# A change to a kernel

A Trainium2 kernel in raw Bass. Each change is traced through the code before it is run; then its result is given, and at the end why.

## The inputs

From the reference program:

~~~python
kernel_name = 'mk_adj_preln_d2_adj_256_a7e1ba'
~~~

The reference program's inputs, by name, type and shape:

~~~text
x: float32 [8, 2048, 256]
adj: int32 [2048, 2048]
L0_gnn_Wq: float32 [256, 256]
L0_gnn_bq: float32 [256]
L0_gnn_Wk: float32 [256, 256]
L0_gnn_bk: float32 [256]
L0_gnn_Wv: float32 [256, 256]
L0_gnn_bv: float32 [256]
L0_gnn_Wo: float32 [256, 256]
L0_gnn_bo: float32 [256]
L0_gnn_gamma: float32 [256]
L0_gnn_beta: float32 [256]
L1_gnn_W: float32 [256, 256]
L1_gnn_a: float32 [128]
~~~

## The kernel

This version passes the check below. Parts that the changes do not touch are left out, as marked.

~~~python
import math
import concourse.bass as bass
from concourse import mybir
from contextlib import ExitStack
ALU = mybir.AluOpType
ACT = mybir.ActivationFunctionType
AX_X = mybir.AxisListType.X
F32 = mybir.dt.float32
F16 = mybir.dt.float16
I32 = mybir.dt.int32
U8 = mybir.dt.uint8
RMAX = bass.bass_isa.ReduceOp.max
P = 128
IW = 512
CHUNK = 256
CLIP = 10.0
EPS = 1e-5
ALPHA = 0.2
BEHIND = 2
LAG = 2
EBUF = 8
def spread(ap, n):
    p, m = ap.shape
    return ap.rearrange("p (a m) -> p a m", a=1).broadcast_to([p, n, m])
def layer0(nc, x, adjT, wqT, bq, wkT, bk, wvT, bv, bv_cols, woT, bo, gamma, beta, x1):
    B, N, F = x.shape
    NT = N // P
    KT = F // P
    D = F // 4
    PAIRS = F // (2 * D)
    IB = N // IW
    NCH = N // CHUNK
    JC = CHUNK // P
    assert PAIRS == KT == 2 and 2 * D == P and JC == 2 and NT % EBUF == 0
    LO, HI = math.exp(-CLIP), math.exp(CLIP)
    G_TR, G_V, G_QK, G_WO = KT * NT // 4, NT // 2, 2 * IB, NT // 2
    G_FIRST = G_TR + G_QK + G_V
    G_B = G_QK + G_QK + G_V
    J_B = G_WO + G_TR
    T_IB, T_PR, T_B = NT, IB * NT, PAIRS * IB * NT
    C_IB, C_PR, C_B = NCH, IB * NCH, PAIRS * IB * NCH
    CUT_FIRST, CUT_OTHER = (set(), {1, 3, 5, 7, 9, 11, 13}), {3, 11}
    ADD_FIRST, ADD_OTHER = ({NCH - 1}, {NCH - 1}), set(range(NCH)) - {1, 5}
    assert all(NT - 1 not in s for s in (*CUT_FIRST, CUT_OTHER))
    assert all(NCH - 1 in s for s in (*ADD_FIRST, ADD_OTHER)) and BEHIND <= JC
    def cuts_of(pr, ib):
        return CUT_FIRST[pr] if isinstance(ib, int) and ib == 0 else CUT_OTHER
    def adds_of(pr, ib):
        return ADD_FIRST[pr] if isinstance(ib, int) and ib == 0 else ADD_OTHER
    def count(b, pr, ib, first, other, upto):
        pair = [len(first[k]) + (IB - 1) * len(other) for k in range(PAIRS)]
        base = b * sum(pair) + sum(pair[:pr])
        if isinstance(ib, int) and ib == 0:
            return base + len([t for t in first[pr] if t <= upto])
        before = ib * len(other) + len([t for t in other if t <= upto])
        more = len(first[pr]) - len(other)
        return base + before + more
    def cuts(b, pr, ib, jt):
        return count(b, pr, ib, CUT_FIRST, CUT_OTHER, jt)
    def cuts_scalar(b, pr, ib, jt):
        return count(b, pr, ib, [set(range(NT)) - s for s in CUT_FIRST], set(range(NT)) - CUT_OTHER, jt)
    def adds(b, pr, ib, c):
        return count(b, pr, ib, ADD_FIRST, ADD_OTHER, c)
    S_K, S_Q = 8 * 16, 4 * 16
    with ExitStack() as ctx_:
        def sb(name, shape, dt):
            return ctx_.enter_context(nc.sbuf_tensor(name, shape, dt))
        def sem(name):
            return ctx_.enter_context(nc.semaphore(name))
# ... lines 70 to 74 left out
        v = sb("a_v", [P, NT, F], F32)
        ctxT = sb("a_ctxT", [P, PAIRS, N], F32)
        q_st = sb("a_q_st", [P, 2, N], F16)
        kh_st = sb("a_kh_st", [P, 2, N], F16)
        kl_st = sb("a_kl_st", [P, 2, N], F16)
        e = sb("a_e", [P, EBUF, 2, IW], F32)
        q_hi, q_lo, k_hi, k_lo = (e[:, EBUF // 2 + i, :, :].rearrange("p a n -> p (a n)").bitcast(F16)
                                  for i in range(4))
        wq, wk = sb("a_wq", [P, KT, F], F32), sb("a_wk", [P, KT, F], F32)
        wv, wo = sb("a_wv", [P, KT, F], F32), sb("a_wo", [P, KT, F], F32)
        bq_c, bk_c = sb("a_bq", [P, PAIRS], F32), sb("a_bk", [P, PAIRS], F32)
        bv_r, bo_r = sb("a_bv", [P, F], F32), sb("a_bo", [P, F], F32)
        gamma_r, beta_r = sb("a_gamma", [P, F], F32), sb("a_beta", [P, F], F32)
        both = sb("a_both", [P, 2, 2, IW], F32)
        h_sum = sb("a_h_sum", [P, KT, NCH], F32)
        v_sum = sb("a_v_sum", [P, PAIRS, NCH], F32)
        bv_c, bv_lo = sb("a_bv_c", [P, PAIRS], F32), sb("a_bv_lo", [P, PAIRS], F32)
        consts = sb("a_consts", [P, 3], F32)
        minus_lo, lo_sum, half_neg = (consts[:, i:i + 1] for i in range(3))
# ... lines 94 to 101 left out
        sc = ctx_.enter_context(nc.psum_tensor("a_sc", [P, 4, IW], F32))
        num = ctx_.enter_context(nc.psum_tensor("a_num", [P, 2, IW], F32))
        den = ctx_.enter_context(nc.psum_tensor("a_den", [P, IW], F32))
        pj = ctx_.enter_context(nc.psum_tensor("a_pj", [P, IW], F32))
        weights_in = sem("a_weights_in")
        adj_in = [sem("a_adj_in0"), sem("a_adj_in1")]
        mask_built = sem("a_mask_built")
        const_ready = sem("a_const_ready")
        x_in = sem("a_x_in")
        xr_in = sem("a_xr_in")
        x1_stored = sem("a_x1_stored")
        stats_made = sem("a_stats_made")
        waited = sem("a_waited")
        mv_ready = sem("a_mv_ready")
        pool_step = sem("a_pool_step")
        rstd_ready = sem("a_rstd_ready")
        shift_ready = sem("a_shift_ready")
        kept = sem("a_kept")
        h_ready = sem("a_h_ready")
        o_ready = sem("a_o_ready")
        bias_added = sem("a_bias_added")
        group_ready = sem("a_group_ready")
        group_free = sem("a_group_free")
        behind_ready = sem("a_behind_ready")
        behind_free = sem("a_behind_free")
        hi_ready = sem("a_hi_ready")
        k_stacked, q_stacked = sem("a_k_stacked"), sem("a_q_stacked")
        scores_ready = sem("a_scores_ready")
        exp_ready = sem("a_exp_ready")
        cut = sem("a_cut")
        cut_here = sem("a_cut_here")
        p_ready = sem("a_p_ready")
        both_ready = sem("a_both_ready")
        den_made = sem("a_den_made")
        h_summed = sem("a_h_summed")
        v_sum_ready = sem("a_v_sum_ready")
        v_sum_made = sem("a_v_sum_made")
        bv_scaled = sem("a_bv_scaled")
        p_used = sem("a_p_used")
        ln_ready = sem("a_ln_ready")
        inverse_ready = sem("a_inverse_ready")
        chunk_free = sem("a_chunk_free")
        ctx_added = sem("a_ctx_added")
        ctx_done = sem("a_ctx_done")
        post_step = sem("a_post_step")
        out_ready = sem("a_out_ready")
        block = ctx_.enter_context(nc.Block())
        def stage(t):
            return e[:, 2 * (t % 2):2 * (t % 2) + 2, :, :].rearrange("p a b n -> p (a b n)").bitcast(I32)
        def rows_of(dram, b):
            return dram[bass.ds(b, 1), :, :].rearrange("a (t p) f -> p (a t) f", p=P)
        def g_qk1(b):
            return b * G_B + G_FIRST
        def g_qk_next(b):
            return b * G_B + G_FIRST + G_QK
        def g_v_next(b):
            return b * G_B + G_FIRST + G_QK + G_QK
        def j_wo(b):
            return b * J_B - G_WO
        def j_tr(b, first):
            return 0 if first else b * J_B
        @block.sync
        def _(sp):
            sp.dma_start(h[:], rows_of(x, 0)).then_inc(x_in, 16)
            for w, src in ((wq, wqT), (wk, wkT), (wv, wvT), (wo, woT)):
                sp.dma_start(w[:], src.rearrange("(k p) n -> p k n", p=P)).then_inc(weights_in, 16)
            for c, src in ((bq_c, bq), (bk_c, bk), (bv_c, bv_cols)):
                sp.dma_start(c[:], src).then_inc(weights_in, 16)
            for r, src in ((bv_r, bv), (bo_r, bo), (gamma_r, gamma), (beta_r, beta)):
                sp.dma_start(r[:], src.rearrange("(a n) -> a n", a=1).broadcast_to([P, F])).then_inc(weights_in, 16)
            for t in range(NT):
                if t >= 2:
                    sp.wait_ge(mask_built, t - 1)
                sp.dma_start(stage(t), adjT[t * P:(t + 1) * P, :]).then_inc(adj_in[t % 2], 16)
            def stack(g):
                sp.wait_ge(group_free, g + 4 + IB)
                for hd in range(2):
                    mine = slice(hd * D, (hd + 1) * D)
                    for dst, src in ((kh_st, k_hi), (kl_st, k_lo)):
                        sp.dma_start(dst[0:D, hd, :], src[mine, :]).then_inc(k_stacked, 16)
                        sp.dma_start(dst[D:P, hd, :], src[mine, :]).then_inc(k_stacked, 16)
                sp.wait_ge(group_free, g + 4 + 2 * IB)
                for hd in range(2):
                    mine = slice(hd * D, (hd + 1) * D)
                    sp.dma_start(q_st[0:D, hd, :], q_hi[mine, :]).then_inc(q_stacked, 16)
                    sp.dma_start(q_st[D:P, hd, :], q_lo[mine, :]).then_inc(q_stacked, 16)
            def store(b):
                sp.wait_ge(out_ready, b + 1)
                sp.sem_inc(waited, 1)
                sp.dma_start(rows_of(x1, b), o[:]).then_inc(x1_stored, 16)
            def batch(b, first, nxt):
                if nxt:
                    if first:
                        sp.wait_ge(group_free, G_TR + 4)
                    else:
                        sp.wait_ge(behind_free, j_wo(b) + 1)
                        sp.sem_inc(waited, 1)
                    sp.dma_start(h[:], rows_of(x, b + 1)).then_inc(x_in, 16)
                if not first:
                    store(b - 1)
                sp.dma_start(xr[:], rows_of(x, b)).then_inc(xr_in, 16)
                stack(g_qk1(b))
                if nxt:
                    stack(g_qk_next(b))
            sp.sem_inc(x1_stored, 16)
            stack(G_TR)
            batch(0, True, True)
            with sp.Fori(1, B - 1) as b:
                batch(b, False, True)
            batch(B - 1, False, False)
# ... lines 212 to 230 left out
            def batch(b, first, nxt):
                if not first:
                    make_rstd(2 * b, rstd_o)
                if nxt:
                    make_rstd(2 * b + 1, rstd_x)
                pool.wait_ge(o_ready, (b + 1) * NT)
                nc.gpsimd.tensor_tensor(o[:], o[:], spread(bo_r[:], NT), ALU.add).then_inc(bias_added, 1)
                nc.gpsimd.tensor_tensor(xr[:], xr[:], spread(beta_r[:], NT), ALU.add).then_inc(bias_added, 1)
# ... lines 239 to 245 left out
        def _(act):
            nc.scalar.preload_act_table_set("natural_log_exp_and_others")
            act.sem_inc(ln_ready, 1)
            def make_h(t):
                nc.scalar.activation(h[:, t, :], h[:, t, :], ACT.Relu, bias=shift_x[:, t:t + 1],
                                     scale=rstd_x[:, t:t + 1]).then_inc(h_ready, 1)
            def make_o(t):
                nc.scalar.activation(o[:, t, :], xr[:, t, :], ACT.Relu, bias=shift_r[:, t:t + 1],
                                     scale=rstd_r[:, t:t + 1]).then_inc(o_ready, 1)
            def high_halves(first, pr):
                for g in range(G_QK):
                    to, bias = ((k_hi, bk_c), (q_hi, bq_c))[g // IB]
                    act.wait_ge(group_ready, first + g + 1)
                    nc.scalar.activation(to[:, (g % IB) * IW:(g % IB + 1) * IW], sc[:, g % 4, :], ACT.Identity,
                                         bias=bias[:, pr:pr + 1]).then_inc(hi_ready, 1)
            def invert(done):
                act.wait_ge(den_made, done + 3)
                act.wait_ge(ctx_added, done + 1)
                nc.scalar.activation(part[:], den[:], ACT.Ln, bias=lo_sum).then_inc(ln_ready, 1)
                act.wait_ge(ln_ready, done + 2)
                nc.scalar.activation(part[:], part[:], ACT.Exp, scale=-1.0).then_inc(inverse_ready, 1)
            def cut_low(at, jt):
                slot = e[:, jt % EBUF, :, :]
                act.wait_ge(exp_ready, at + 1)
                nc.scalar.activation(slot, slot, ACT.Relu, bias=minus_lo).then_inc(cut, 1)
            def scale_v_sums(b):
                act.wait_ge(v_sum_ready, b + 1)
                for pr in range(PAIRS):
                    last = nc.scalar.activation(v_sum[:, pr, :], den[:, pr * NCH:(pr + 1) * NCH], ACT.Identity,
                                                bias=bv_lo[:, pr:pr + 1], scale=LO)
                last.then_inc(v_sum_made, 1)
            def attend(b, pr, nxt):
                t0, c0 = b * T_B + pr * T_PR, b * C_B + pr * C_PR
                def block_of(ib, first):
                    for jt in range(NT):
                        at = t0 + ib * T_IB + jt
                        act.wait_ge(scores_ready, at + 1)
                        act.wait_ge(p_used, at + (2 if jt % JC == 0 else 1))
                        nc.scalar.activation(e[:, jt % EBUF, :, :], sc[:, 2 * (jt % 2):2 * (jt % 2) + 2, :],
                                             ACT.Exp, scale=float(D) ** -0.5).then_inc(exp_ready, 1)
                        if not (first and jt == 0) and jt - 1 not in cuts_of(pr, ib):
                            cut_low(at - 1, (jt - 1) % NT)
                        if first and pr == 1:
                            if nxt:
                                make_h(jt)
                            make_o(jt)
                        if jt % JC == 0 and not (first and jt < LAG * JC):
                            invert(c0 + ib * C_IB + jt // JC - LAG)
                if pr == 1:
                    act.wait_ge(xr_in, 16 * b + 16)
                    act.wait_ge(kept, b + 1)
                    if nxt:
                        act.wait_ge(shift_ready, b + 2)
                block_of(0, True)
                with act.Fori(1, IB) as ib:
                    block_of(ib, False)
                cut_low(t0 + T_PR - 1, NT - 1)
                for c in range(LAG):
                    invert(c0 + C_PR - LAG + c)
            def batch(b, nxt):
                attend(b, 0, nxt)
                high_halves(g_qk1(b), 1)
                act.wait_ge(x1_stored, 16 * b + 16)
                attend(b, 1, nxt)
                if nxt:
                    high_halves(g_qk_next(b), 0)
                    scale_v_sums(b + 1)
            act.wait_ge(shift_ready, 1)
            for t in range(NT):
                make_h(t)
            act.wait_ge(weights_in, 176)
            high_halves(G_TR, 0)
            act.wait_ge(const_ready, 4)
            act.wait_ge(bv_scaled, 1)
            scale_v_sums(0)
            act.wait_ge(mask_built, NT)
            with act.Fori(0, B - 1) as b:
                batch(b, True)
            batch(B - 1, False)
        @block.vector
        def _(dve):
            dve.sem_inc(group_free, 4)
            dve.sem_inc(chunk_free, 2)
            dve.sem_inc(ctx_added, 1)
            dve.sem_inc(behind_free, 1)
            def stats_of(src, t):
                nc.vector.bn_stats(stats[:, t, :], src[:, t, :]).then_inc(stats_made, 1)
            def aggregate(k):
                dve.wait_ge(stats_made, (k + 1) * NT)
                dve.sem_inc(waited, 1)
# ... lines 336 to 338 left out
            def make_shift(k):
                dve.wait_ge(rstd_ready, k + 1)
                nc.vector.scalar_tensor_tensor(shift_x[:], mv[:, :, 0], -1.0, rstd_x[:], ALU.mult,
                                               ALU.mult).then_inc(shift_ready, 1)
            def keep():
                nc.vector.tensor_copy(rstd_r[:], rstd_x[:])
                nc.vector.tensor_copy(shift_r[:], shift_x[:]).then_inc(kept, 1)
            def move_hT(first):
                for g in range(G_TR):
                    dve.wait_ge(group_ready, first + g + 1)
                    nc.vector.tensor_copy(hT[:, g % KT, (g // KT) * IW:(g // KT + 1) * IW],
                                          sc[:, g % 4, :]).then_inc(group_free, 1)
            def low_half(first, g, pr, halves):
                hi, lo, bias = ((k_hi, k_lo, bk_c), (q_hi, q_lo, bq_c))[g // IB]
                cols = slice((g % IB) * IW, (g % IB + 1) * IW)
                dve.wait_ge(hi_ready, halves + g + 1)
                nc.vector.scalar_tensor_tensor(lo[:, cols], sc[:, g % 4, :], bias[:, pr:pr + 1],
                                               hi[:, cols], ALU.add, ALU.subtract).then_inc(group_free, 1)
            def move_v(first, g):
                dve.wait_ge(group_ready, first + g + 1)
                nc.vector.tensor_tensor(v[:, 2 * g:2 * g + 2, :], sc[:, g % 4, :].rearrange("p (a f) -> p a f", a=2),
                                        spread(bv_r[:], 2), ALU.add).then_inc(group_free, 1)
            def sum_h():
                nc.vector.reduce_sum(h_sum[:], hT[:].rearrange("p k (c n) -> p k c n", c=NCH),
                                     axis=AX_X).then_inc(h_summed, 1)
            def weigh(b, pr, at, ib, jt):
                slot = e[:, jt % EBUF, :, :]
                if jt in cuts_of(pr, ib):
                    dve.wait_ge(exp_ready, at + 1)
                    nc.vector.tensor_scalar(slot, slot, LO, 0.0, ALU.subtract, ALU.max).then_inc(cut_here, 1)
                    dve.wait_ge(cut_here, cuts(b, pr, ib, jt))
                else:
                    dve.wait_ge(cut, cuts_scalar(b, pr, ib, jt))
                nc.vector.scalar_tensor_tensor(slot, slot, HI - LO, spread(mask[:, jt, bass.ds(ib * IW, IW)], 2),
                                               ALU.min, ALU.mult).then_inc(p_ready, 1)
            def add_tiles(at, done, jt):
                dve.wait_ge(p_ready, at + 1)
                dve.wait_ge(den_made, done + 1)
                nc.vector.tensor_tensor(both[:, (jt // JC) % 2, :, :], e[:, (jt - 1) % EBUF, :, :], e[:, jt % EBUF, :, :],
                                        ALU.add).then_inc(both_ready, 1)
            def normalise(done, pr, c, cols, fresh):
                dve.wait_ge(p_used, EBUF + JC * (done + 1))
                dve.wait_ge(inverse_ready, done + 1)
                nc.vector.scalar_tensor_tensor(part[:], num[:, c % 2, :], v_sum[:, pr, c:c + 1],
                                               part[:], ALU.add, ALU.mult).then_inc(chunk_free, 1)
                dve.wait_ge(chunk_free, done + 3)
                if fresh:
                    nc.vector.tensor_copy(cols, part[:]).then_inc(ctx_added, 1)
                else:
                    nc.vector.tensor_tensor(cols, cols, part[:], ALU.add).then_inc(ctx_added, 1)
            def add_context(b, g, j):
                dve.wait_ge(behind_ready, j + 1)
                rows = o[:, 2 * g:2 * g + 2, :]
                nc.vector.tensor_tensor(rows, pj[:].rearrange("p (a f) -> p a f", a=2), rows,
                                        ALU.add).then_inc(behind_free, 1)
            def stats_of_o(g, j):
                dve.wait_ge(behind_free, j + 2)
                stats_of(o, 2 * g)
                stats_of(o, 2 * g + 1)
            def move_hT_group(g, j):
                dve.wait_ge(behind_ready, j + 1)
                nc.vector.tensor_copy(hT[:, g % KT, (g // KT) * IW:(g // KT + 1) * IW], pj[:]).then_inc(behind_free, 1)
            def centre(t):
                nc.vector.scalar_tensor_tensor(o[:, t, :], o[:, t, :], mv[:, t, 0:1], gamma_r[:], ALU.subtract,
                                               ALU.mult).then_inc(post_step, 1)
            def finish(b, t):
                dve.wait_ge(post_step, b * NT + t + 1)
                return nc.vector.scalar_tensor_tensor(o[:, t, :], o[:, t, :], rstd_o[:, t:t + 1], xr[:, t, :],
                                                      ALU.mult, ALU.add)
            def attend(b, pr, first_b, nxt):
                t0, c0 = b * T_B + pr * T_PR, b * C_B + pr * C_PR
                end_last = pr == 0 and not first_b
                def block_of(ib, first, last):
                    for jt in range(NT):
                        if jt % JC == 0 and not (first and jt < LAG * JC):
                            c = jt // JC - LAG
                            cols = ctxT[:, pr, bass.ds((ib if c >= 0 else ib - 1) * IW, IW)]
                            normalise(c0 + ib * C_IB + c, pr, c % NCH, cols, c == 0)
                        weigh(b, pr, t0 + ib * T_IB + jt, ib, jt)
                        if jt % JC == JC - 1 and jt // JC in adds_of(pr, ib):
                            add_tiles(t0 + ib * T_IB + jt, c0 + ib * C_IB + jt // JC, jt)
                        if first and end_last:
                            if jt == 0:
                                dve.wait_ge(bias_added, 2 * b)
                            if jt < G_WO:
                                add_context(b - 1, jt, j_wo(b) + jt)
                            if 1 <= jt <= G_WO:
                                stats_of_o(jt - 1, j_wo(b) + jt - 1)
                            if jt == G_WO + 1:
                                aggregate(2 * b)
                            if jt == G_WO + 2:
                                dve.wait_ge(mv_ready, 2 * b + 1)
                            if jt >= G_WO + 2:
                                for t in range(3 * (jt - G_WO - 2), min(3 * (jt - G_WO - 1), NT)):
                                    centre(t)
                        if last and pr == 0 and nxt:
                            if jt == 0:
                                dve.wait_ge(x_in, 16 * b + 32)
                            stats_of(h, jt)
                        if last and pr == 1 and nxt and jt < G_TR:
                            move_hT_group(jt, j_tr(b, first_b) + jt)
                block_of(0, True, False)
                if end_last:
                    dve.wait_ge(rstd_ready, 2 * b + 1)
                    for t in range(NT):
                        last = finish(b - 1, t)
                    last.then_inc(out_ready, 1)
                with dve.Fori(1, IB - 1) as ib:
                    block_of(ib, False, False)
                block_of(IB - 1, False, True)
                if pr == 0 and nxt:
                    aggregate(2 * b + 1)
                for c in range(NCH - LAG, NCH):
                    normalise(c0 + C_PR - NCH + c, pr, c, ctxT[:, pr, N - IW:N], False)
                if pr == 0 and nxt:
                    make_shift(2 * b + 1)
            def batch(b, first, nxt):
                dve.wait_ge(v_sum_made, b + 1)
                attend(b, 0, first, nxt)
                for g in range(G_QK):
                    low_half(g_qk1(b), g, 1, (2 * b + 1) * G_QK)
                attend(b, 1, first, nxt)
                nc.vector.drain().then_inc(ctx_done, 1)
                if nxt:
                    keep()
                    for g in range(G_QK):
                        low_half(g_qk_next(b), g, 0, (2 * b + 2) * G_QK)
                    dve.wait_ge(behind_free, j_wo(b + 1) + 1)
                    sum_h()
                    for g in range(G_V):
                        move_v(g_v_next(b), g)
                else:
                    dve.wait_ge(bias_added, 2 * b + 2)
                    for g in range(G_WO):
                        add_context(b, g, j_wo(b + 1) - G_TR + g)
                        stats_of_o(g, j_wo(b + 1) - G_TR + g)
                    aggregate(2 * b + 1)
                    dve.wait_ge(mv_ready, 2 * b + 2)
                    for t in range(NT):
                        centre(t)
                    dve.wait_ge(rstd_ready, 2 * b + 2)
                    for t in range(NT):
                        last = finish(b, t)
                    last.then_inc(out_ready, 1)
# ... lines 483 to 493 left out
            move_hT(0)
            for g in range(G_QK):
                low_half(G_TR, g, 0, 0)
            nc.vector.tensor_scalar(bv_lo[:], bv_c[:], CHUNK * LO, None, ALU.mult).then_inc(bv_scaled, 1)
            dve.wait_ge(group_free, G_TR + 4)
            sum_h()
            for g in range(G_V):
                move_v(G_TR + G_QK, g)
            batch(0, True, True)
            with dve.Fori(1, B - 1) as b:
                batch(b, False, True)
            batch(B - 1, False, False)
        @block.tensor
        def _(pe):
            pe.wait_ge(const_ready, 4)
            pe.sem_inc(p_used, EBUF)
            pe.sem_inc(den_made, 2)
            def group(g):
                pe.wait_ge(group_free, g + 1)
            def transpose_h(first, tiles):
                for g in range(G_TR):
                    group(first + g)
                    pe.wait_ge(h_ready, tiles + 4 * (g // KT) + 4)
                    for k in range(4):
                        t = 4 * (g // KT) + k
                        last = nc.tensor.transpose(sc[:, g % 4, k * P:(k + 1) * P],
                                                   h[:, t, (g % KT) * P:(g % KT + 1) * P], ident[:])
                    last.then_inc(group_ready, 1)
            def project_qk(first, pr):
                for g in range(G_QK):
                    group(first + g)
                    w = (wk, wq)[g // IB]
                    for kt in range(KT):
                        last = nc.tensor.matmul(sc[:, g % 4, :], w[:, kt, pr * P:(pr + 1) * P],
                                                hT[:, kt, (g % IB) * IW:(g % IB + 1) * IW],
                                                start=(kt == 0), stop=(kt == KT - 1))
                    last.then_inc(group_ready, 1)
            def project_v(first):
                for g in range(G_V):
                    group(first + g)
                    for k in range(2):
                        t = 2 * g + k
                        for kt in range(KT):
                            last = nc.tensor.matmul(sc[:, g % 4, k * F:(k + 1) * F], hT[:, kt, t * P:(t + 1) * P],
                                                    wv[:, kt, :], start=(kt == 0), stop=(kt == KT - 1))
                    last.then_inc(group_ready, 1)
            def project_context(g, j):
                pe.wait_ge(behind_free, j + 1)
                for k in range(2):
                    t = 2 * g + k
                    for pr in range(PAIRS):
                        last = nc.tensor.matmul(pj[:, k * F:(k + 1) * F], ctxT[:, pr, t * P:(t + 1) * P],
                                                wo[:, pr, :], start=(pr == 0), stop=(pr == PAIRS - 1))
                last.then_inc(behind_ready, 1)
            def transpose_next(g, j):
                pe.wait_ge(behind_free, j + 1)
                for k in range(4):
                    last = nc.tensor.transpose(pj[:, k * P:(k + 1) * P],
                                               h[:, 4 * (g // KT) + k, (g % KT) * P:(g % KT + 1) * P], ident[:])
                last.then_inc(behind_ready, 1)
            def score(ib, jt):
                rows = slice(jt * P, (jt + 1) * P)
                for hd in range(2):
                    out = sc[:, 2 * (jt % 2) + hd, :]
                    q = q_st[:, hd, bass.ds(ib * IW, IW)]
                    nc.tensor.matmul(out, kh_st[:, hd, rows], q, start=True, stop=False)
                    last = nc.tensor.matmul(out, kl_st[:, hd, rows], q, start=False, stop=True)
                last.then_inc(scores_ready, 1)
            def sum_v(b):
                pe.wait_ge(h_summed, b + 1)
                for pr in range(PAIRS):
                    for kt in range(KT):
                        last = nc.tensor.matmul(den[:, pr * NCH:(pr + 1) * NCH], wv[:, kt, pr * P:(pr + 1) * P],
                                                h_sum[:, kt, :], start=(kt == 0), stop=(kt == KT - 1))
                last.then_inc(v_sum_ready, 1)
            def apply(at, done, jt, pr, inc):
                c = (jt // JC) % 2
                if jt % JC == 0:
                    pe.wait_ge(chunk_free, done + 1)
                pe.wait_ge(p_ready, at + 1)
                for hd in range(2):
                    last = nc.tensor.matmul(num[hd * D:(hd + 1) * D, c, :],
                                            v[:, jt, pr * P + hd * D:pr * P + (hd + 1) * D],
                                            e[:, jt % EBUF, hd, :], start=(jt % JC == 0), stop=(jt % JC == JC - 1))
                if inc:
                    last.then_inc(p_used, inc)
            def sum_added(done, c, added):
                pe.wait_ge(both_ready, added)
                pe.wait_ge(ln_ready, done + 1)
                for hd in range(2):
                    last = nc.tensor.matmul(den[hd * D:(hd + 1) * D, :], ones[:], both[:, c % 2, hd, :],
                                            start=True, stop=True)
                last.then_inc(den_made, 1)
            def sum_tiles(at, done, jt):
                pe.wait_ge(p_ready, at + 1)
                pe.wait_ge(ln_ready, done + 1)
                for k in range(JC):
                    for hd in range(2):
                        last = nc.tensor.matmul(den[hd * D:(hd + 1) * D, :], ones[:],
                                                e[:, (jt - 1 + k) % EBUF, hd, :], start=(k == 0), stop=(k == JC - 1))
                last.then_inc(den_made, 1)
            def attend(b, pr, first_b, nxt):
                t0, c0 = b * T_B + pr * T_PR, b * C_B + pr * C_PR
                pe.wait_ge(k_stacked, (b * PAIRS + pr + 1) * S_K)
                pe.wait_ge(q_stacked, (b * PAIRS + pr + 1) * S_Q)
                score(0, 0)
                score(0, 1)
                if pr == 0:
                    pe.wait_ge(v_sum_made, b + 1)
                def follow(ib, jt):
                    at, chunk = t0 + ib * T_IB + jt, c0 + ib * C_IB + jt // JC
                    c = (jt // JC) % NCH
                    added = jt < 0 or c in adds_of(pr, ib)
                    if jt % JC == JC - 1:
                        if added:
                            sum_added(chunk, c, adds(b, pr, ib, jt // JC))
                        else:
                            sum_tiles(at, chunk, jt % NT)
                    apply(at, chunk, jt % NT, pr, 1 if added else (2 if jt % JC == JC - 1 else 0))
                def block_of(ib, first, last):
                    for jt in range(NT):
                        if jt + 2 < NT or not last:
                            pe.wait_ge(exp_ready, t0 + ib * T_IB + jt + 1)
                            score(ib + (jt + 2) // NT, (jt + 2) % NT)
                        if not (first and jt < BEHIND):
                            follow(ib, jt - BEHIND)
                        if first and pr == 0 and not first_b and jt < G_WO:
                            project_context(jt, j_wo(b) + jt)
                        if last and pr == 1 and nxt and jt < G_TR:
                            if jt == 0:
                                pe.wait_ge(h_ready, (b + 2) * NT)
                            transpose_next(jt, j_tr(b, first_b) + jt)
                block_of(0, True, False)
                with pe.Fori(1, IB - 1) as ib:
                    block_of(ib, False, False)
                block_of(IB - 1, False, True)
                for k in range(BEHIND):
                    follow(IB, k - BEHIND)
            def batch(b, first, nxt):
                pe.wait_ge(group_free, g_qk1(b) + 4)
                attend(b, 0, first, nxt)
                project_qk(g_qk1(b), 1)
                pe.wait_ge(group_free, g_qk1(b) + G_QK + 4)
                attend(b, 1, first, nxt)
                if nxt:
                    pe.wait_ge(behind_free, j_wo(b + 1) + 1)
                    project_qk(g_qk_next(b), 0)
                    project_v(g_v_next(b))
                    sum_v(b + 1)
                pe.wait_ge(ctx_done, b + 1)
                if not nxt:
                    for g in range(G_WO):
                        project_context(g, j_wo(b + 1) - G_TR + g)
            transpose_h(0, 0)
            pe.wait_ge(weights_in, 176)
            pe.wait_ge(group_free, G_TR + 4)
            project_qk(G_TR, 0)
            project_v(G_TR + G_QK)
            sum_v(0)
            batch(0, True, True)
            with pe.Fori(1, B - 1) as b:
                batch(b, False, True)
            batch(B - 1, False, False)
def layer1(nc, x1, adjT, w, a, s_dram, out):
    B, N, F = x1.shape
    NT, KT, D = N // P, F // P, F // 4
    HEADS = F // D
    HW = 2 * IW
    FX = F + 2 * HEADS
    NH = KT * N // HW
    TB = NH * NT
    PB = 4
    TK = IW // P
    G_TR, G_PJ = KT * NT // 4, NT
    G_PREP = G_TR + G_PJ + 2
    G_END = 3
    ROWS, MEAN = G_PREP - 2, G_PREP - 1
    assert NH == 4 and KT == 2 and NT == 16
    behind = {t: [] for t in range(TB)}
    for n in range(NH):
        for k in range(G_END):
# ... lines 675 to 682 left out
    with ExitStack() as ctx_:
        def sb(name, shape, dt):
            return ctx_.enter_context(nc.sbuf_tensor(name, shape, dt))
        def sem(name):
            return ctx_.enter_context(nc.semaphore(name))
# ... lines 688 to 720 left out
        num = ctx_.enter_context(nc.psum_tensor("b_num", [P, 2, 2, IW], F32))
        den = ctx_.enter_context(nc.psum_tensor("b_den", [P, 2, IW], F32))
        pj = ctx_.enter_context(nc.psum_tensor("b_pj", [P, 2, IW], F32))
# ... lines 724 to 736 left out
        waited = sem("b_waited")
# ... lines 738 to 754 left out
        p_ready = sem("b_p_ready")
        p_used = sem("b_p_used")
        sums_copied = sem("b_sums_copied")
        end_ready = sem("b_end_ready")
# ... lines 759 to 764 left out
        def groups_of(first, nxt):
            return [g for g in order if (nxt or g[0] == "end") and not (first and g[:2] == ("end", -1))]
        def bank_of(first, nxt):
            begin = G_PREP if first else G_PREP + len(groups_of(True, True))
            assert len(groups_of(False, True)) % 2 == 0
            return {g: (begin + i) % 2 for i, g in enumerate(groups_of(first, nxt))}
        def last_banks():
            used = G_PREP + len(groups_of(True, True)) + len(groups_of(False, False))
            return [(used + k) % 2 for k in range(G_END)]
        def batches(eng, batch):
            batch(0, True, True)
            with eng.Fori(1, B - 1) as b:
                batch(b, False, True)
            batch(B - 1, False, False)
        def stage(t):
            return p[:, t % 2, :, :].rearrange("p a n -> p (a n)").bitcast(I32)
        def stage_h(t):
            return p[:, 2 + t % 2, 0, :].bitcast(F16)
        def rows_of(dram, b):
            return dram[bass.ds(b, 1), :, :].rearrange("a (t p) f -> p (a t) f", p=P)
        def part_of(dram, b, n):
            rows = dram[bass.ds(b, 1), (n % 2) * HW:(n % 2 + 1) * HW, (n // 2) * P:(n // 2 + 1) * P]
            return rows.rearrange("a (t p) f -> p (a t) f", p=P)
        @block.sync
        def _(sp):
# ... lines 790 to 802 left out
            def spread_s(b, heads):
                for hd in heads:
                    row = s_dram[hd * NT:(hd + 1) * NT, :].rearrange("(a t) p -> a (t p)", a=1)
                    sp.dma_start(r[:, hd, :], row.broadcast_to([P, N])).then_inc(s_in[hd], 16)
            def load_part(b, n, first):
                if not (first and n < 2):
                    sp.wait_ge(out_stored[n % 2], 16 * (2 * b + n // 2))
                    sp.sem_inc(waited, 1)
                sp.dma_start(xr[:, n % 2, :, :], part_of(x1, b, n)).then_inc(xr_in[n % 2], 16)
            def store_part(b, n):
                sp.wait_ge(out_ready, b * NH + n + 1)
                sp.sem_inc(waited, 1)
                sp.dma_start(part_of(out, b, n), xr[:, n % 2, :, :]).then_inc(out_stored[n % 2], 16)
            def batch(b, first, nxt):
                load_part(b, 0, first)
                if not first:
                    sp.wait_ge(p_ready, b * TB)
                    sp.sem_inc(waited, 1)
                spread_s(b, (2, 3))
                if nxt:
                    sp.wait_ge(u_ready[1], b + 1)
                    sp.sem_inc(waited, 1)
                    sp.dma_start(hv[:], rows_of(x1, b + 1)).then_inc(x_in, 16)
                if not first:
                    store_part(b - 1, 3)
                load_part(b, 1, first)
                store_part(b, 0)
                load_part(b, 2, first)
                store_part(b, 1)
                load_part(b, 3, first)
                if nxt:
                    for hd in (2, 3):
                        sp.wait_ge(s_in[hd], 16 * b + 16)
                        sp.sem_inc(waited, 1)
                    rows_out(b + 1)
                    sp.wait_ge(p_ready, b * TB + TB // 2)
                    sp.sem_inc(waited, 1)
                    spread_s(b + 1, (0, 1))
                store_part(b, 2)
# ... lines 842 to 865 left out
        @block.scalar
        def _(act):
            nc.scalar.preload_act_table_set("natural_log_exp_and_others")
            def make_h(b):
                act.wait_ge(shift_ready, b + 1)
                for t in range(NT):
                    nc.scalar.activation(hv[:, t, :], hv[:, t, :], ACT.Relu, bias=shift[:, t:t + 1],
                                         scale=rstd[:, t:t + 1]).then_inc(h_ready, 1)
            def move_group(b, k, bank):
                act.wait_ge(prep_ready, b * G_PREP + k + 1)
                if k < G_TR:
                    nc.scalar.activation(hT[:, k % KT, (k // KT) * IW:(k // KT + 1) * IW], pj[:, bank, :],
                                         ACT.Copy).then_inc(prep_free, 1)
                elif k < G_TR + G_PJ:
                    nc.scalar.activation(hv[:, k - G_TR, :], pj[:, bank, 0:F], ACT.Copy)
                    nc.scalar.activation(sd[:, k - G_TR, :], pj[:, bank, F:FX], ACT.Copy).then_inc(prep_free, 1)
# ... lines 882 to 885 left out
            def make_gq(b):
                act.wait_ge(tops_scaled, b + 1)
                for hd in range(HEADS):
                    d = sd[:, :, HEADS + hd]
# ... lines 890 to 893 left out
            def make_r(b, heads):
                for hd in heads:
                    act.wait_ge(s_in[hd], 16 * b + 16)
                    nc.scalar.activation(r[:, hd, :], r[:, hd, :], ACT.Relu, bias=top[:, hd:hd + 1]).then_inc(relu_r, 1)
                    act.wait_ge(relu_r, b * HEADS + hd + 1)
                    nc.scalar.activation(r[:, hd, :], r[:, hd, :], ACT.Exp, scale=ALPHA - 1.0).then_inc(r_ready, 1)
            def copy_sums(b, n):
                act.wait_ge(p_used, PB + (b * NH + n + 1) * NT)
                nc.scalar.activation(den_s[:, n % 2, :], den[:, n % 2, :], ACT.Copy).then_inc(sums_copied, 1)
                nc.scalar.activation(num_s[:, n % 2, :, :], num[:, n % 2, :, :], ACT.Copy).then_inc(sums_copied, 1)
            def exp_neg(b, n):
                act.wait_ge(neg_ready, b * NH + n + 1)
                nc.scalar.activation(neg[:], neg[:], ACT.Exp).then_inc(neg_exp, 1)
            def batch(b, first, nxt):
                at = bank_of(first, nxt)
                def move(k0, k1):
                    if nxt:
                        for k in range(k0, k1):
                            move_group(b + 1, k, at[("prep", k)])
                if not first:
                    copy_sums(b - 1, 3)
                make_r(b, (2, 3))
                if not first:
                    exp_neg(b - 1, 3)
                copy_sums(b, 0)
                exp_neg(b, 0)
                if nxt:
                    make_h(b + 1)
                copy_sums(b, 1)
                move(0, 6)
                exp_neg(b, 1)
                move(6, G_TR + G_PJ)
                copy_sums(b, 2)
                move(ROWS, ROWS + 1)
                if nxt:
                    make_gq(b + 1)
                    move(MEAN, MEAN + 1)
                exp_neg(b, 2)
                if nxt:
                    make_r(b + 1, (0, 1))
# ... lines 934 to 942 left out
        def _(dve):
            def stats_of(t):
                nc.vector.bn_stats(stats[:, t, :], hv[:, t, :]).then_inc(stats_made, 1)
# ... lines 946 to 951 left out
            def make_shift(b):
                dve.wait_ge(rstd_ready, b + 1)
                nc.vector.scalar_tensor_tensor(shift[:], mv[:, :, 0], -1.0, rstd[:], ALU.mult,
                                               ALU.mult).then_inc(shift_ready, 1)
# ... lines 956 to 960 left out
            def scale_top(b):
                dve.wait_ge(top_ready, b + 1)
                nc.vector.tensor_scalar(top_g[:], top[:], -ALPHA, None, ALU.mult)
                nc.vector.tensor_scalar(top_q[:], top[:], ALPHA - 1.0, None, ALU.mult).then_inc(tops_scaled, 1)
# ... lines 965 to 972 left out
            def weigh(b, n, jt):
                dve.wait_ge(p_used, b * TB + n * NT + jt + 1)
                cols = slice((n % 2) * HW, (n % 2 + 1) * HW)
                for k in range(2):
# ... lines 977 to 1002 left out
            def batch(b, first, nxt):
                at = bank_of(first, nxt)
                if not first:
                    dve.wait_ge(p_ready, b * TB)
                nc.vector.tensor_copy(q[:], q_next[:]).then_inc(q_taken, 1)
                dve.wait_ge(q_taken, b + 1)
                for n in range(NH):
                    if n % 2 == 0:
                        dve.wait_ge(r_ready, b * HEADS + n + 2)
                    for jt in range(NT):
                        weigh(b, n, jt)
                        i = n * NT + jt
                        if i in (4, 5):
                            make_u(b, i - 2)
                        if jt == 6 and not (first and n == 0):
                            bb, nn = (b, n - 1) if n else (b - 1, 3)
                            finish_sums(bb, nn, [at[("end", n - 1, k)] for k in range(G_END)])
                        if jt == 9 and not (first and n == 0):
                            finish_elu(*((b, n - 1) if n else (b - 1, 3)))
                        if nxt:
                            if 10 <= i < 10 + NT:
                                if i == 10:
                                    dve.wait_ge(x_in, 16 * b + 32)
                                stats_of(i - 10)
                            if i == 26:
                                aggregate(b + 1)
                            if i == 28:
                                make_shift(b + 1)
                            if i == 49:
                                take_s(b + 1)
                            if i == 50:
                                scale_top(b + 1)
                            if i in (52, 53):
                                make_u(b + 1, i - 52)
# ... lines 1037 to 1073 left out
        def _(pe):
# ... lines 1075 to 1104 left out
            def released(b, group):
                if group[0] == "prep":
                    return prep_free, (b + 1) * G_PREP + group[1] + 1
                return end_free, (b * NH + group[1]) * G_END + group[2] + 1
            def batch(b, first, nxt):
                groups, at = groups_of(first, nxt), bank_of(first, nxt)
                if first:
                    before = [(prep_free, ROWS + 1), (prep_free, MEAN + 1)]
                else:
                    before = [released(b - 1, g_) for g_ in order[-2:]]
                frees = before + [released(b, g_) for g_ in groups]
                done = 0
                for n in range(NH):
                    s, pr = n % 2, n // 2
                    m = b * NH + n
                    rows = (n % 2) * HW
                    if not (first and n < 2):
                        pe.wait_ge(sums_copied, 2 * (m - 1))
                    if n % 2 == 0:
                        if n == 0:
                            pe.wait_ge(prep_free, (b + 1) * G_PREP)
                        pe.wait_ge(u_ready[pr], b + 1)
                    for ib in range(2):
                        alone = lone[0:1, rows + ib * IW:rows + (ib + 1) * IW]
                        for k in range(2):
                            nc.tensor.matmul(num[k * D:(k + 1) * D, s, ib, :],
                                             mean_v[0:1, pr * P + k * D:pr * P + (k + 1) * D], alone,
                                             start=True, stop=False)
                    for ib in range(2):
                        alone = lone[0:1, rows + ib * IW:rows + (ib + 1) * IW]
                        for k in range(2):
                            c = 2 * k + ib
                            nc.tensor.matmul(den[c * 32:(c + 1) * 32, s, :], ones[0:1, :], alone,
                                             start=True, stop=False)
                    for jt in range(NT):
                        end = jt == NT - 1
                        pe.wait_ge(p_ready, b * TB + n * NT + jt + 1)
                        for ib in range(2):
                            for k in range(2):
                                nc.tensor.matmul(num[k * D:(k + 1) * D, s, ib, :],
                                                 u[:, jt, pr * P + k * D:pr * P + (k + 1) * D],
                                                 p[:, jt % PB, k, ib * IW:(ib + 1) * IW], start=False, stop=end)
                        for ib in range(2):
                            for k in range(2):
                                c = 2 * k + ib
                                last = nc.tensor.matmul(den[c * 32:(c + 1) * 32, s, :], g32[:, jt, 2 * pr + k, :],
                                                        p[:, jt % PB, k, ib * IW:(ib + 1) * IW],
                                                        start=False, stop=end)
                        last.then_inc(p_used, 1)
                        for g_ in behind[n * NT + jt]:
                            if g_ not in at:
                                continue
                            pe.wait_ge(*frees[done])
                            done += 1
                            if g_[0] == "prep":
                                prepare(b + 1, g_[1], at[g_])
                            else:
                                bb, nn = (b, g_[1]) if g_[1] >= 0 else (b - 1, 3)
                                finish(bb, nn, g_[2], at[g_])
# ... lines 1164 to 1190 left out
def kernel(**inputs):
# ... lines 1192 to 1197 left out
    def put(name, a):
        a = _np.ascontiguousarray(a)
        arrays[name] = a
        return nc.dram_tensor(name, a.shape, _mybir.dt.from_np(a.dtype), kind="ExternalInput").ap()
    x = _np.asarray(inputs["x"])
    B, N, F = x.shape
# ... lines 1204 to 1211 left out
    x1 = nc.dram_tensor("x1", (B, N, F), f32, kind="Internal").ap()
    s_rows = nc.dram_tensor("s_rows", (4 * N // P, P), f32, kind="Internal").ap()
    out = nc.dram_tensor("out", (B, N, F), f32, kind="ExternalOutput").ap()
# ... lines 1215 to 1219 left out
~~~

## The check

Each version is built for the chip and then run in the instruction-level simulator with its race detector on. The run must end, and the outputs must be finite and agree with the reference within bounds. A version can fail by a data race, a semaphore race, a deadlock, NaN or inf, wrong values, a read of memory that it has not written, or a refusal by the build. The simulator fills memory that was never written with NaN and refuses most reads of bytes that still belong to an earlier tile.

## Change 1, to the kernel above

~~~diff
--- before.py
+++ after.py
@@ -126,6 +126,7 @@
         behind_free = sem("a_behind_free")
         hi_ready = sem("a_hi_ready")
         k_stacked, q_stacked = sem("a_k_stacked"), sem("a_q_stacked")
+        q_begun = sem("a_q_begun")
         scores_ready = sem("a_scores_ready")
         exp_ready = sem("a_exp_ready")
         cut = sem("a_cut")
@@ -180,11 +181,12 @@
                     for dst, src in ((kh_st, k_hi), (kl_st, k_lo)):
                         sp.dma_start(dst[0:D, hd, :], src[mine, :]).then_inc(k_stacked, 16)
                         sp.dma_start(dst[D:P, hd, :], src[mine, :]).then_inc(k_stacked, 16)
-                sp.wait_ge(group_free, g + 4 + 2 * IB)
-                for hd in range(2):
-                    mine = slice(hd * D, (hd + 1) * D)
-                    sp.dma_start(q_st[0:D, hd, :], q_hi[mine, :]).then_inc(q_stacked, 16)
-                    sp.dma_start(q_st[D:P, hd, :], q_lo[mine, :]).then_inc(q_stacked, 16)
+                for cols, free, done in ((slice(0, IW), IB + 1, q_begun), (slice(IW, N), 2 * IB, q_stacked)):
+                    sp.wait_ge(group_free, g + 4 + free)
+                    for hd in range(2):
+                        mine = slice(hd * D, (hd + 1) * D)
+                        sp.dma_start(q_st[0:D, hd, cols], q_hi[mine, cols]).then_inc(done, 16)
+                        sp.dma_start(q_st[D:P, hd, cols], q_lo[mine, cols]).then_inc(done, 16)
             def store(b):
                 sp.wait_ge(out_ready, b + 1)
                 sp.sem_inc(waited, 1)
@@ -281,6 +283,8 @@
                         at = t0 + ib * T_IB + jt
                         act.wait_ge(scores_ready, at + 1)
                         act.wait_ge(p_used, at + (2 if jt % JC == 0 else 1))
+                        if first and jt == EBUF // 2:
+                            act.wait_ge(q_stacked, (b * PAIRS + pr + 1) * S_Q)
                         nc.scalar.activation(e[:, jt % EBUF, :, :], sc[:, 2 * (jt % 2):2 * (jt % 2) + 2, :],
                                              ACT.Exp, scale=float(D) ** -0.5).then_inc(exp_ready, 1)
                         if not (first and jt == 0) and jt - 1 not in cuts_of(pr, ib):
@@ -304,10 +308,12 @@
                     invert(c0 + C_PR - LAG + c)
             def batch(b, nxt):
                 attend(b, 0, nxt)
+                act.wait_ge(p_used, EBUF + b * T_B + T_PR)
                 high_halves(g_qk1(b), 1)
                 act.wait_ge(x1_stored, 16 * b + 16)
                 attend(b, 1, nxt)
                 if nxt:
+                    act.wait_ge(p_used, EBUF + b * T_B + T_B)
                     high_halves(g_qk_next(b), 0)
                     scale_v_sums(b + 1)
             act.wait_ge(shift_ready, 1)
@@ -519,8 +525,8 @@
                         last = nc.tensor.transpose(sc[:, g % 4, k * P:(k + 1) * P],
                                                    h[:, t, (g % KT) * P:(g % KT + 1) * P], ident[:])
                     last.then_inc(group_ready, 1)
-            def project_qk(first, pr):
-                for g in range(G_QK):
+            def project_qk(first, pr, groups):
+                for g in groups:
                     group(first + g)
                     w = (wk, wq)[g // IB]
                     for kt in range(KT):
@@ -592,12 +598,13 @@
                         last = nc.tensor.matmul(den[hd * D:(hd + 1) * D, :], ones[:],
                                                 e[:, (jt - 1 + k) % EBUF, hd, :], start=(k == 0), stop=(k == JC - 1))
                 last.then_inc(den_made, 1)
-            def attend(b, pr, first_b, nxt):
+            def attend(b, pr, first_b, nxt, free_at):
                 t0, c0 = b * T_B + pr * T_PR, b * C_B + pr * C_PR
                 pe.wait_ge(k_stacked, (b * PAIRS + pr + 1) * S_K)
-                pe.wait_ge(q_stacked, (b * PAIRS + pr + 1) * S_Q)
-                score(0, 0)
-                score(0, 1)
+                pe.wait_ge(q_begun, (b * PAIRS + pr + 1) * S_Q)
+                for k in range(2):
+                    pe.wait_ge(group_free, free_at + 2 * k - 2)
+                    score(0, k)
                 if pr == 0:
                     pe.wait_ge(v_sum_made, b + 1)
                 def follow(ib, jt):
@@ -614,7 +621,15 @@
                     for jt in range(NT):
                         if jt + 2 < NT or not last:
                             pe.wait_ge(exp_ready, t0 + ib * T_IB + jt + 1)
+                            if jt + 2 == NT:
+                                pe.wait_ge(q_stacked, (b * PAIRS + pr + 1) * S_Q)
                             score(ib + (jt + 2) // NT, (jt + 2) % NT)
+                        elif pr == 0 or nxt:
+                            pe.wait_ge(exp_ready, t0 + ib * T_IB + jt + 1)
+                            if pr and jt + 2 == NT:
+                                pe.wait_ge(behind_free, j_wo(b + 1) + 1)
+                            k = 2 * (jt + 2 - NT)
+                            project_qk((g_qk1, g_qk_next)[pr](b), 1 - pr, (k, k + 1))
                         if not (first and jt < BEHIND):
                             follow(ib, jt - BEHIND)
                         if first and pr == 0 and not first_b and jt < G_WO:
@@ -630,14 +645,11 @@
                 for k in range(BEHIND):
                     follow(IB, k - BEHIND)
             def batch(b, first, nxt):
-                pe.wait_ge(group_free, g_qk1(b) + 4)
-                attend(b, 0, first, nxt)
-                project_qk(g_qk1(b), 1)
-                pe.wait_ge(group_free, g_qk1(b) + G_QK + 4)
-                attend(b, 1, first, nxt)
+                attend(b, 0, first, nxt, g_qk1(b) + 4)
+                project_qk(g_qk1(b), 1, range(IB, G_QK))
+                attend(b, 1, first, nxt, g_qk1(b) + G_QK + 4)
                 if nxt:
-                    pe.wait_ge(behind_free, j_wo(b + 1) + 1)
-                    project_qk(g_qk_next(b), 0)
+                    project_qk(g_qk_next(b), 0, range(IB, G_QK))
                     project_v(g_v_next(b))
                     sum_v(b + 1)
                 pe.wait_ge(ctx_done, b + 1)
@@ -647,7 +659,7 @@
             transpose_h(0, 0)
             pe.wait_ge(weights_in, 176)
             pe.wait_ge(group_free, G_TR + 4)
-            project_qk(G_TR, 0)
+            project_qk(G_TR, 0, range(G_QK))
             project_v(G_TR + G_QK)
             sum_v(0)
             batch(0, True, True)
~~~

### Trace

1. The hunks, in diff order.
   - A new semaphore `q_begun`.
   - `stack` splits the Q copies into columns 0:512 (`q_begun`, threshold `IB + 1`) and 512:N (`q_stacked`, threshold `2 * IB`).
   - ACT waits for `q_stacked` before the Exp at `first and jt == EBUF // 2`.
   - ACT waits for `p_used` before both in-loop `high_halves` calls.
   - `project_qk` takes a list of groups.
   - PE `attend` takes `free_at`, waits for `q_begun`, and waits for the score banks to be free in two steps.
   - PE `block_of` waits for `q_stacked` before the first score of the next block. In the last block it projects K groups 0 to 3 at jt 14 and 15.
   - PE `batch` drops its `group_free` waits and projects only groups 4 to 7 after `attend`. The opening call projects all 8.

2. Numbers. `NT == 16` gives N = 2048, IB = 4, NCH = 8, G_TR = G_QK = G_V = G_WO = 8, G_B = 24, G_FIRST = 24, T_PR = 64, T_B = 128. Every first group index (8, 24, 32, 40, ...) is a multiple of 4, so the bank `g % 4` equals the absolute group modulo 4. Slots of `e`: q_hi 4, q_lo 5, k_hi 6, k_lo 7.

3. Early K projection and PSUM. In the last block, jt = 14 waits `exp_ready >= t0 + 48 + 15`, so the Exp of tile 14 has finished reading banks 0 and 1; groups k = 0, 1 write banks 0 and 1. At jt = 15 the wait is one higher and groups 2, 3 write banks 2 and 3. Does another engine read those banks then? The Exp of tile 15 may run during the first step, but it reads banks 2 and 3. DVE reads `sc` only after `group_ready` and `hi_ready`. No bank meets two engines.

4. Do the `group(first + g)` waits hold up there? For g = 0 to 3 they need at most first + 4. `attend` has already waited for `group_free >= free_at`, which for pr 0 is g_qk1 + 4, and for pr 1 g_qk1 + 12 = g_qk_next + 4. They pass at once.

5. Can the new `exp_ready` waits deadlock? At jt = 14, PE has done `follow` through tile 11. The Exp of tile 14 needs p_used >= at + 2, that is 8 tiles consumed, and ACT's earlier `invert` of chunk 4 needs den for tiles 8 and 9; both are done. At jt = 15, ACT must first finish `invert` of chunk 5, needing den for tiles 10 and 11 (issued at PE iteration 13) and `ctx_added` for chunk 4. DVE normalises chunk 4 at its jt = 12, needing tiles through 9 and the inverse of chunk 4. Nothing in that chain needs PE iteration 15, so it moves.

6. hT for the pr 1 case. The early projection for the next batch reads the new `hT`. The wait is `behind_free >= j_wo(b + 1) + 1`; for b = 0 that is 9, which is the initial 1 plus eight `move_hT_group` increments. For b = 1, transposes use j 16 to 23 and the wait is 25. DVE makes these moves at its jt 0 to 7, whose latest `normalise` needs tiles through 3 only. The operand is complete and the wait is reachable. For pr 0, `hT` is still the current batch's, since `move_hT_group` runs only with pr 1.

7. Aliasing of `e`. K groups are ready now before tiles 12 to 15, which occupy slots 4 to 7, have been consumed. Could `high_halves` overwrite k_hi in slot 6 too early? ACT waits `p_used >= EBUF + b * T_B + T_PR`. Each chunk adds 2 to p_used (1 + 1 or 0 + 2), so 64 per pair plus the initial 8: the threshold means every apply is complete. Denominator reads come before the final apply on PE, and the Trainium skill's TensorE page says matmuls complete in program order. Added chunks read `e` on DVE before `both_ready`, which precedes the PE apply. The second wait has the same form with T_B = 128. DVE writes k_lo only after `hi_ready`. The slots are protected.

8. Is that p_used value reachable? After the K groups, PE runs the remaining `follow` calls, including `follow(IB, -2)` and `follow(IB, -1)`, and only then calls `project_qk(..., range(IB, G_QK))`, which needs `group_free` from the K groups. No cycle.

9. kh_st and kl_st overwrite. The K stack DMA waits for `group_free >= g + 8`, after DVE's low halves, after ACT's p_used wait. All earlier scores on PE precede the final apply. q_st is rewritten later still. Closed by that chain.

10. Partial Q stack. The threshold g + 4 + 5 includes the initial 4 and Q group 0, absolute g + 4. q_hi and q_lo columns 0:512 are written; `low_half` waits for `hi_ready`, so the ACT write is covered as well. Later groups write columns from 512, disjoint from the DMA's reads. Each half issues 4 DMAs, 64 per stack on its own semaphore, equal to S_Q. PE block 0 reads `bass.ds(0, 512)` only; before `score(1, 0)` at jt = 14 it waits for `q_stacked`. Every q_st byte is written before its read.

11. Do the late Q DMAs race with Exp writing slots 4 and 5? ACT waits for `q_stacked` in block 0 at jt = 4, the first Exp into slot 4; slot 5 follows in order. Slots 6 and 7 are covered because PE waited for `k_stacked` before any score and ACT waits for `scores_ready`. The DMA depends only on low halves that DVE finishes before its `attend`, so ACT is not blocked for ever.

12. Score start. `score(0, 0)` waits `free_at - 2`, leaving only the last two groups, whose banks are 2 and 3 (Q groups 6, 7 or V groups 6, 7). DVE increments in issue order, since the Trainium skill gives VectorE a strict FIFO. `score(0, 1)` waits `free_at`. Banks 0 and 1 are free for the first, 2 and 3 for the second.

13. Semaphore mixing. Can a later stack's increments meet an older `q_begun` or `q_stacked` wait? The next stack needs groups which PE projects after those waits, and ACT's high halves come after its own wait. The increments are ordered. The last batch with pr 1 takes neither branch, matching `nxt` False and no further `high_halves`.

14. Build matters: one more semaphore stays below the 256 on the core, of which some are reserved, no SBUF is added, and the new operands are fp16 column slices of existing tensors. All callers pass the new arguments.

15. The riskiest new access is ACT's `high_halves` writing `k_hi` in slot 6 while PE still consumes the last tiles; `act.wait_ge(p_used, EBUF + b * T_B + T_PR)` closes it. The Q DMA reading slots 4 and 5 is closed by the jt = 4 wait. No fault remains in the printed lines, so the forecast is a pass.

Verdict before the run: it passes the check (chance of passing: 90 in 100).

### Result

The version passed the check.

## Why change 1 passed

A near version failed with a data race:

~~~text
RaceCondition: Single-core race (core 0)
WRITE(a_e) without proper synchronization with prior op READ(a_e) that updates a_q_stacked to 16, but this WRITE only waited on a_q_stacked >= 0. The prior op is SDMA packets on HWDGE queue of SP (qSPDynamicHW) engines 0,1,2,3,4,5,6,7,8,9,10,11,12,13,14,15 (#40 on engine 0).
Prior Instruction I-110 :  SP DMACopy wait:S[a_group_free]>=20 out=[dt.float16@a_q_st_set+512:[[4096, 64], [1, 1536]]] in=[dt.float16@a_e_set+8704:[[16384, 64], [1, 1536]]] queue=qSPDynamicHW mode=Copy oob_is_err=True cce_op=AluOpType.bypass single_packet=False ant_dge_precooked=False  update:S[a_q_stacked]+=16
[cut]
~~~

From that version to this one:

~~~diff
--- before.py
+++ after.py
@@ -284,4 +284,6 @@
                         act.wait_ge(scores_ready, at + 1)
                         act.wait_ge(p_used, at + (2 if jt % JC == 0 else 1))
+                        if first and jt == EBUF // 2:
+                            act.wait_ge(q_stacked, (b * PAIRS + pr + 1) * S_Q)
                         nc.scalar.activation(e[:, jt % EBUF, :, :], sc[:, 2 * (jt % 2):2 * (jt % 2) + 2, :],
                                              ACT.Exp, scale=float(D) ** -0.5).then_inc(exp_ready, 1)
~~~

The place most likely to break is the aliasing of Q halves with exponential slots: `q_hi` and `q_lo` are slots 4 and 5 of `e`. PE now starts scoring after `q_begun`, while the DMAs for columns 512:2048 may still be reading those slots. Formerly PE waited for `q_stacked` before `score(0, 0)`, and ACT's `scores_ready` wait carried that order to Exp.

The added `act.wait_ge(q_stacked, (b * PAIRS + pr + 1) * S_Q)` at `jt == EBUF // 2` restores it before the first Exp into slot 4; slot 5 follows on ACT. Four copies of 16 give the required 64.

The near version lacks exactly these lines. Its read at `a_e_set+8704` is slot 4 (8192 fp16 elements) plus 512, with 1536 columns: the first late `q_hi` copy. `a_group_free>=20` is 8 + 4 + 8. The unsynchronised WRITE, whose instruction is cut from the message, is likely the Exp at tile 4. The rule comes from the message and the code: an overwrite must be ordered after the DMA's read. The Trainium skill says only the full 16 shows that a DMA's data has landed.

The other guard, `p_used` before `high_halves`, keeps pending tiles from overwrite; its removal was not run.

The trace in hindsight. The forecast was right. Step 11 decided it, naming the exact wait whose absence gave the race. Step 3 says DVE reads `sc` "only after `group_ready` and `hi_ready`"; `move_hT` and `move_v` wait for `group_ready` alone, while `low_half` waits for `hi_ready`. Its K-group conclusion stands. Step 11 says the DMA "depends only on low halves"; SP must also first pass its earlier waits, such as `out_ready` in `store(b - 1)`. DVE makes the `out_ready` increment in pair 0, before the low halves of `g_qk1`, so no deadlock follows from it. The counts in steps 2, 4 to 7, 10 and 12 recount correctly. The pass settles the simulator's view of ordering and progress, not the chip's.

To carry over. When one DMA completion wait is split so that compute starts on the first part, check which other engine relied on the old wait, through a chain, before overwriting the DMA's source buffer.
